# A change to a kernel

A Trainium2 kernel in Tile for eight cores. Each change is traced through the code before it is run; then its result is given, and at the end why.

## The inputs

From the reference program:

~~~python
kernel_name = 'mk_hybrid_d1_jaxref_r4_ee0142'
~~~

The reference program's inputs, by name, type and shape, before any split over the cores:

~~~text
L0_attn_a_batch: bfloat16 [2, 2048, 256]
L0_attn_a_W_qkv: bfloat16 [256, 768]
L0_attn_a_u_qkv: bfloat16 [768]
L0_attn_a_sigma_qkv: bfloat16 [1]
L0_attn_a_W_proj: bfloat16 [256, 256]
L0_attn_a_u_proj: bfloat16 [256]
L0_attn_a_sigma_proj: bfloat16 [1]
L0_attn_b_W1: bfloat16 [256, 256]
L0_attn_b_b1: bfloat16 [256]
L0_attn_b_W2: bfloat16 [16, 256]
L0_attn_b_b2: bfloat16 [16]
L0_attn_b_W3: bfloat16 [16, 256]
L0_attn_b_b3: bfloat16 [16]
L0_attn_b_A: bfloat16 [256, 16]
L0_ffn_gate_w: bfloat16 [8, 256]
L0_ffn_gate_b: bfloat16 [8]
L0_ffn_w1: bfloat16 [8, 256, 256]
L0_ffn_b1: bfloat16 [8, 256]
L0_ffn_w3: bfloat16 [8, 256, 256]
L0_ffn_b3: bfloat16 [8, 256]
L0_ffn_w2: bfloat16 [8, 256, 256]
L0_ffn_b2: bfloat16 [8, 256]
L0_ffn_ws1: bfloat16 [512, 256]
L0_ffn_bs1: bfloat16 [512]
L0_ffn_ws3: bfloat16 [512, 256]
L0_ffn_bs3: bfloat16 [512]
L0_ffn_ws2: bfloat16 [256, 512]
L0_ffn_bs2: bfloat16 [256]
~~~

## The kernel

This version passes the check below.

~~~python
from contextlib import ExitStack
import concourse.bass as bass
from concourse import mybir
from concourse.mybir import ActivationFunctionType as AF
from concourse.mybir import AluOpType as ALU
BF = mybir.dt.bfloat16
F32 = mybir.dt.float32
FH = mybir.dt.float16
PX = "L0_"
def input_shard_spec():
    return {"L0_attn_a_batch": ("core_a", None, None)}
def bcast(ap, axis, n):
    shape = list(ap.shape)
    new = ap.unsqueeze(axis)
    return new.to_broadcast(shape[:axis] + [n] + shape[axis:])
def kernel(tc, ins, outs):
    nc = tc.nc
    out = outs[0]
    I = {k[3:]: v for k, v in ins.items()}
    es = ExitStack()
    with es:
        const = es.enter_context(tc.sbuf_pool(name="const", bufs=1))
        wk = es.enter_context(tc.sbuf_pool(name="wk", bufs=2))
        pp = es.enter_context(tc.sbuf_pool(name="pp", bufs=4))
        psS = es.enter_context(tc.psum_pool(name="psS", bufs=2))
        psA = es.enter_context(tc.psum_pool(name="psA", bufs=1))
        psB = es.enter_context(tc.psum_pool(name="psB", bufs=2))
        psY = es.enter_context(tc.psum_pool(name="psY", bufs=1))
        jreg = nc.sync.partition_id() % 4
        x = I["attn_a_batch"]
        xb = const.tile([128, 16, 256], BF, name="xb")
        xo = const.tile([128, 4, 256], BF, name="xo")
        xv = x[0].rearrange("(t p) d -> p t d", p=128)
        nc.sync.dma_start(out=xb[:, 0:4, :], in_=xv[:, 0:4, :])
        xov = x[0].rearrange("(s i j) d -> j i s d", j=4, i=128)
        nc.sync.dma_start(out=xo[:], in_=xov[bass.ds(jreg, 1)].rearrange("o i s d -> (o i) s d"))
        wqkv = const.tile([128, 2, 768], BF, name="wqkv")
        nc.scalar.dma_start(out=wqkv[:], in_=I["attn_a_W_qkv"][:, :].rearrange("(k p) n -> p k n", p=128))
        for b in range(1, 4):
            nc.sync.dma_start(out=xb[:, 4 * b : 4 * b + 4, :], in_=xv[:, 4 * b : 4 * b + 4, :])
        uq = const.tile([128, 768], BF, name="uq")
        nc.scalar.dma_start(out=uq[:], in_=I["attn_a_u_qkv"][None, :].to_broadcast([128, 768]))
        wproj = const.tile([128, 2, 256], BF, name="wproj")
        nc.sync.dma_start(out=wproj[:], in_=I["attn_a_W_proj"][:, :].rearrange("(k p) n -> p k n", p=128))
        up = const.tile([128, 256], BF, name="up")
        nc.sync.dma_start(out=up[:], in_=I["attn_a_u_proj"][None, :].to_broadcast([128, 256]))
        sg = const.tile([128, 2], BF, name="sg")
        nc.sync.dma_start(out=sg[:, 0:1], in_=I["attn_a_sigma_qkv"][None, :].to_broadcast([128, 1]))
        nc.sync.dma_start(out=sg[:, 1:2], in_=I["attn_a_sigma_proj"][None, :].to_broadcast([128, 1]))
        n1 = const.tile([128, 20, 256], BF, name="n1")
        n3 = const.tile([128, 20, 256], BF, name="n3")
        n2 = const.tile([128, 8, 2, 256], BF, name="n2")
        n2s = const.tile([128, 2, 512], BF, name="n2s")
        nS = const.tile([128, 2, 256], BF, name="nS")
        nBC = const.tile([32, 256], BF, name="nBC")
        nG = const.tile([8, 256], BF, name="nG")
        brow = const.tile([48, 128], BF, name="brow")
        b2a = const.tile([9, 256], BF, name="b2a")
        bBC = const.tile([32, 1], BF, name="bBC")
        bG = const.tile([8, 1], BF, name="bG")
        nc.gpsimd.dma_start(out=brow[0:16, :], in_=I["ffn_b1"][:, :].rearrange("e (m p) -> (e m) p", p=128))
        nc.gpsimd.dma_start(out=brow[16:20, :], in_=I["ffn_bs1"][:].rearrange("(m p) -> m p", p=128))
        nc.gpsimd.dma_start(out=brow[20:36, :], in_=I["ffn_b3"][:, :].rearrange("e (m p) -> (e m) p", p=128))
        nc.gpsimd.dma_start(out=brow[36:40, :], in_=I["ffn_bs3"][:].rearrange("(m p) -> m p", p=128))
        nc.gpsimd.dma_start(out=brow[40:42, :], in_=I["attn_b_b1"][:].rearrange("(m p) -> m p", p=128))
        w1v = I["ffn_w1"][:, :, :].rearrange("e (m p) d -> p (e m) d", p=128)
        w3v = I["ffn_w3"][:, :, :].rearrange("e (m p) d -> p (e m) d", p=128)
        w2v = I["ffn_w2"][:, :, :].rearrange("e (m p) d -> p e m d", p=128)
        nc.gpsimd.dma_start(out=n1[:, 16:20, :], in_=I["ffn_ws1"][:, :].rearrange("(m p) d -> p m d", p=128))
        nc.gpsimd.dma_start(out=n3[:, 16:20, :], in_=I["ffn_ws3"][:, :].rearrange("(m p) d -> p m d", p=128))
        nc.gpsimd.dma_start(out=n2s[:], in_=I["ffn_ws2"][:, :].rearrange("(m p) d -> p m d", p=128))
        nc.gpsimd.dma_start(out=nG[:], in_=I["ffn_gate_w"][:, :])
        nc.gpsimd.dma_start(out=bG[:], in_=I["ffn_gate_b"][:].rearrange("(p o) -> p o", o=1))
        for g in range(2):
            nc.sync.dma_start(out=n1[:, 8 * g : 8 * g + 8, :], in_=w1v[:, 8 * g : 8 * g + 8, :])
            nc.sync.dma_start(out=n3[:, 8 * g : 8 * g + 8, :], in_=w3v[:, 8 * g : 8 * g + 8, :])
            nc.sync.dma_start(out=n2[:, 4 * g : 4 * g + 4], in_=w2v[:, 4 * g : 4 * g + 4])
        nc.gpsimd.dma_start(out=nS[:], in_=I["attn_b_W1"][:, :].rearrange("(m p) d -> p m d", p=128))
        nc.gpsimd.dma_start(out=nBC[0:16, :], in_=I["attn_b_W2"][:, :])
        nc.gpsimd.dma_start(out=nBC[16:32, :], in_=I["attn_b_W3"][:, :])
        nc.gpsimd.dma_start(out=bBC[0:16, :], in_=I["attn_b_b2"][:].rearrange("(p o) -> p o", o=1))
        nc.gpsimd.dma_start(out=bBC[16:32, :], in_=I["attn_b_b3"][:].rearrange("(p o) -> p o", o=1))
        nc.gpsimd.dma_start(out=b2a[0:8, :], in_=I["ffn_b2"][:, :])
        nc.gpsimd.dma_start(out=b2a[8:9, :], in_=I["ffn_bs2"][None, :])
        idf = const.tile([128, 128], F32, name="idf")
        ident = const.tile([128, 128], BF, name="ident")
        hident = const.tile([128, 128], FH, name="hident")
        identh = const.tile([128, 128], FH, name="identh")
        nc.gpsimd.memset(idf[:], 1.0)
        nc.gpsimd.affine_select(out=idf[:], in_=idf[:], pattern=[[1, 128]], compare_op=ALU.is_equal, fill=0.0, base=0, channel_multiplier=-1)
        nc.vector.tensor_copy(ident[:], idf[:])
        nc.vector.tensor_scalar_mul(hident[:], idf[:], 0.5)
        nc.vector.tensor_copy(identh[:], idf[:])
        ones = const.tile([128, 128], F32, name="ones")
        nc.vector.memset(ones[:], 1.0)
        mhalf = const.tile([128, 4], F32, name="mhalf")
        nc.vector.memset(mhalf[:], -0.5)
        phalf = const.tile([128, 1], F32, name="phalf")
        nc.vector.memset(phalf[:], 0.5)
        hm = const.tile([128, 8], F32, name="hm")
        nc.gpsimd.memset(hm[:], 1.0)
        nc.gpsimd.affine_select(out=hm[:], in_=hm[:], pattern=[[-16, 8]], compare_op=ALU.is_ge, fill=0.0, base=0, channel_multiplier=1)
        nc.gpsimd.affine_select(out=hm[:], in_=hm[:], pattern=[[16, 8]], compare_op=ALU.is_ge, fill=0.0, base=15, channel_multiplier=-1)
        mk4 = const.tile([128, 4, 32], BF, name="mk4")
        nc.gpsimd.memset(mk4[:], 1.0)
        nc.gpsimd.affine_select(out=mk4[:], in_=mk4[:], pattern=[[1, 4], [4, 32]], compare_op=ALU.is_ge, fill=0.0, base=0, channel_multiplier=-1)
        mask = const.tile([128, 32], BF, name="mask")
        jg = nc.gpsimd.partition_id() % 4
        nc.gpsimd.tensor_copy(mask[:], mk4[:, bass.ds(jg, 1), :].rearrange("p o i -> p (o i)"))
        def spectral(w, u, n):
            v = const.tile([128, 2], F32, name="spv%d" % n)
            vb = const.tile([128, 2], BF, name="spvb%d" % n)
            junk = wk.tile([128, n], F32, name="spj%d" % n, bufs=1)
            for k in range(2):
                nc.vector.tensor_tensor_reduce(out=junk[:], in0=w[:, k, :], in1=u[:], scale=1.0, scalar=0.0, op0=ALU.mult, op1=ALU.add, accum_out=v[:, k : k + 1])
            nc.vector.tensor_copy(vb[:], v[:])
            m = n // 128
            pw = psB.tile([128, 8], F32, name="pw", tag="b")
            for c in range(m):
                for k in range(2):
                    nc.tensor.matmul(pw[:, c : c + 1], lhsT=w[:, k, 128 * c : 128 * c + 128], rhs=vb[:, k : k + 1], start=(k == 0), stop=(k == 1))
            cols = const.tile([128, 2], F32, name="spc%d" % n)
            sq = wk.tile([128, 8], F32, name="spsq", bufs=1)
            wv = wk.tile([128, 8], F32, name="spwv", bufs=1)
            nc.vector.tensor_copy(wv[:, 0:m], pw[:, 0:m])
            nc.vector.tensor_tensor_reduce(out=sq[:, 0:m], in0=wv[:, 0:m], in1=wv[:, 0:m], scale=1.0, scalar=0.0, op0=ALU.mult, op1=ALU.add, accum_out=cols[:, 0:1])
            nc.vector.tensor_tensor_reduce(out=sq[:, 0:2], in0=vb[:], in1=vb[:], scale=1.0, scalar=0.0, op0=ALU.mult, op1=ALU.add, accum_out=cols[:, 1:2])
            pc = psB.tile([128, 2], F32, name="pc", tag="b")
            nc.tensor.matmul(pc[:], lhsT=ones[:], rhs=cols[:], start=True, stop=True)
            tot = const.tile([128, 2], F32, name="spt%d" % n)
            nc.vector.tensor_copy(tot[:], pc[:])
            rr = const.tile([128, 1], F32, name="spr%d" % n)
            nc.vector.reciprocal(rr[:], tot[:, 0:1])
            nc.vector.tensor_mul(rr[:], rr[:], tot[:, 1:2])
            return rr
        sgf = const.tile([128, 2], F32, name="sgf")
        nc.vector.tensor_copy(sgf[:], sg[:])
        rq = spectral(wqkv, uq, 768)
        qs = const.tile([128, 1], F32, name="qs")
        nc.vector.tensor_mul(qs[:], sgf[:, 0:1], sgf[:, 0:1])
        nc.vector.tensor_mul(qs[:], qs[:], rq[:])
        hms = const.tile([128, 8], F32, name="hms")
        nc.vector.tensor_scalar(out=hms[:], in0=hm[:], scalar1=qs[:], scalar2=0.25, op0=ALU.mult, op1=ALU.mult)
        def ln_stats(srcs, nt):
            mv = wk.tile([128, 4, 2], F32, name="mv", bufs=4)
            ve = wk.tile([128, 4], F32, name="ve", bufs=4)
            rs = wk.tile([128, 4], F32, name="rs", bufs=4)
            for t in range(nt):
                st = wk.tile([128, 6], F32, name="st", bufs=4)
                nc.vector.bn_stats(out=st[:], in_=srcs[t])
                nc.vector.bn_aggr(out=mv[:, t, :], in_=st[:])
            nc.vector.tensor_scalar_add(ve[:, 0:nt], mv[:, 0:nt, 1], 1e-5)
            nc.gpsimd.tensor_tensor(out=rs[:, 0:nt], in0=ve[:, 0:nt], in1=mhalf[:, 0:nt], op=ALU.pow)
            return mv, rs
        def norm(dst, src, mv, rs, t):
            nc.vector.tensor_scalar(out=dst, in0=src, scalar1=mv[:, t, 0:1], scalar2=rs[:, t : t + 1], op0=ALU.subtract, op1=ALU.mult)
        def ln_block(src, dstT):
            mv, rs = ln_stats([src[:, t, :] for t in range(4)], 4)
            pt = psB.tile([128, 2, 4, 128], BF, name="pt", tag="b")
            for t in range(4):
                xn = wk.tile([128, 256], BF, name="xn", bufs=4)
                norm(xn[:], src[:, t, :], mv, rs, t)
                for k in range(2):
                    nc.tensor.transpose(pt[:, k, t, :], xn[:, 128 * k : 128 * k + 128], ident[:])
            nc.vector.tensor_copy(dstT, pt[:].rearrange("p k t i -> p k (t i)"))
        xnT = const.tile([128, 2, 2048], BF, name="xnT")
        xoT = const.tile([128, 2, 512], BF, name="xoT")
        KT = const.tile([128, 2, 2048], BF, name="KT")
        V = const.tile([128, 16, 16, 18], BF, name="V")
        QB = const.tile([128, 2, 8, 512], BF, name="QB")
        nc.gpsimd.memset(V[:, :, :, 16:17], 1.0)
        def kv_block(b):
            ln_block(xb[:, 4 * b : 4 * b + 4, :], xnT[:, :, 512 * b : 512 * b + 512])
            for m in range(2):
                pk = psB.tile([128, 512], F32, name="pk", tag="b")
                for k in range(2):
                    nc.tensor.matmul(pk[:], lhsT=wqkv[:, k, 256 + 128 * m : 384 + 128 * m], rhs=xnT[:, k, 512 * b : 512 * b + 512], start=(k == 0), stop=(k == 1))
                nc.scalar.copy(KT[:, m, 512 * b : 512 * b + 512], pk[:])
            for t2 in range(2):
                pv = psB.tile([128, 2, 256], F32, name="pv", tag="b")
                for t in range(2):
                    tt = 4 * b + 2 * t2 + t
                    for k in range(2):
                        nc.tensor.matmul(pv[:, t, :], lhsT=xnT[:, k, 128 * tt : 128 * tt + 128], rhs=wqkv[:, k, 512:768], start=(k == 0), stop=(k == 1))
                tt = 4 * b + 2 * t2
                for t in range(2):
                    nc.vector.tensor_copy(V[:, tt + t, :, 0:16], pv[:, t, :].rearrange("p (h d) -> p h d", d=16))
        def q_all():
            ln_block(xo, xoT[:])
            for m in range(2):
                pq = psB.tile([128, 512], F32, name="pq", tag="b")
                for k in range(2):
                    nc.tensor.matmul(pq[:], lhsT=wqkv[:, k, 128 * m : 128 * m + 128], rhs=xoT[:, k, :], start=(k == 0), stop=(k == 1))
                qt = wk.tile([128, 512], BF, name="qt")
                nc.scalar.copy(qt[:], pq[:])
                for h in range(8):
                    nc.vector.tensor_scalar_mul(QB[:, m, h, :], qt[:], hms[:, h : h + 1])
        Pd = {}
        for mm in range(1, 4):
            for m in range(2):
                Pd[mm, m] = const.tile([128, 8, 128], BF, name="pd%d%d" % (mm, m))
                nc.gpsimd.memset(Pd[mm, m][:, :, 0 : 32 * mm], 0.0)
        def attention(s):
            acc = psA.tile([128, 16, 18], F32, name="acc")
            nc.vector.memset(acc[:], 0.0)
            nk = 4 * s + 4
            for kt in range(nk):
                diag = kt >= 4 * s
                mm = kt - 4 * s if diag else 0
                lo = 32 * mm
                w = 128 - lo
                for m in range(2):
                    S = psS.tile([128, 2, 512], F32, name="S")
                    for hf in range(2):
                        nc.tensor.matmul(
                            S[:, hf, 0 : 4 * w],
                            lhsT=KT[:, m, 128 * kt : 128 * kt + 128],
                            rhs=QB[:, m, 4 * hf : 4 * hf + 4, 128 * s + lo : 128 * s + 128],
                            start=True,
                            stop=True,
                        )
                    P = Pd[mm, m] if lo else pp.tile([128, 8, 128], BF, name="P")
                    nc.scalar.activation(
                        out=P[:, :, lo:128].rearrange("p (a b) i -> p a b i", a=2),
                        in_=S[:, :, 0 : 4 * w].rearrange("p a (b i) -> p a b i", b=4),
                        func=AF.Exp,
                    )
                    if diag:
                        nc.gpsimd.tensor_tensor(out=P[:, :, lo : lo + 32], in0=P[:, :, lo : lo + 32], in1=bcast(mask[:], 1, 8), op=ALU.mult)
                    for h in range(8):
                        nc.tensor.matmul(acc[:, 8 * m + h, 0:17], lhsT=P[:, h, :], rhs=V[:, kt, 8 * m + h, 0:17], start=False, stop=(kt == nk - 1), skip_group_check=True)
            return acc
        rp = spectral(wproj, up, 256)
        cpr = const.tile([128, 1], F32, name="cpr")
        rqp = const.tile([128, 1], F32, name="rqp")
        nc.vector.tensor_mul(rqp[:], rq[:], rp[:])
        nc.gpsimd.tensor_tensor(out=rqp[:], in0=rqp[:], in1=phalf[:], op=ALU.pow)
        nc.vector.tensor_mul(cpr[:], sgf[:, 0:1], sgf[:, 1:2])
        nc.vector.tensor_mul(cpr[:], cpr[:], rqp[:])
        upT = const.tile([128, 10, 2, 512], FH, name="upT")
        dnT = const.tile([128, 10, 2, 256], BF, name="dnT")
        sT = const.tile([128, 2, 288], FH, name="sT")
        gT_w = const.tile([128, 2, 8], FH, name="gT_w")
        def prep_bias():
            pb = psB.tile([128, 48], BF, name="pb", tag="b")
            nc.tensor.transpose(pb[:, 0:42], brow[0:42, :], ident[0:42, 0:42])
            bc = const.tile([128, 42], BF, name="bc")
            nc.vector.tensor_copy(bc[:], pb[:, 0:42])
            return bc
        def center(nat, bias, np_=128):
            c = wk.tile([128, 256], FH, name="cen", bufs=6)
            nc.vector.tensor_scalar(out=c[0:np_, 0:255], in0=nat[:, 0:255], scalar1=nat[:, 255:256], scalar2=None, op0=ALU.subtract)
            nc.vector.tensor_copy(c[0:np_, 255:256], bias)
            return c
        def prep_unit(u, bc):
            pt = psB.tile([128, 2, 4, 128], FH, name="ptw", tag="b")
            for ab, nat in enumerate((n1, n3)):
                for m in range(2):
                    i = 2 * u + m
                    cn = center(nat[:, i, :], bc[:, 20 * ab + i : 20 * ab + i + 1])
                    for k in range(2):
                        nc.tensor.transpose(pt[:, k, 2 * ab + m, :], cn[:, 128 * k : 128 * k + 128], identh[:])
            nc.vector.tensor_copy(upT[:, u, :, :], pt[:].rearrange("p k m i -> p k (m i)"))
            pd = psB.tile([128, 2, 2, 128], BF, name="pdw", tag="b")
            for mi in range(2):
                for md in range(2):
                    src = n2[:, u, md, 128 * mi : 128 * mi + 128] if u < 8 else n2s[:, md, 256 * (u - 8) + 128 * mi : 256 * (u - 8) + 128 * mi + 128]
                    nc.tensor.transpose(pd[:, mi, md, :], src, ident[:])
            if u < 8:
                nc.vector.tensor_copy(dnT[:, u, :, :], pd[:].rearrange("p a b i -> p a (b i)"))
            else:
                nc.vector.tensor_scalar_mul(dnT[:, u, :, :], pd[:].rearrange("p a b i -> p a (b i)"), 0.5)
        def prep_small(bc):
            cg = center(nG, bG[:], 8)
            pg = psB.tile([128, 2, 8], FH, name="pg", tag="b")
            for k in range(2):
                nc.tensor.transpose(pg[:, k, :], cg[0:8, 128 * k : 128 * k + 128], identh[0:8, 0:8])
            nc.vector.tensor_copy(gT_w[:], pg[:])
            ps = psB.tile([128, 2, 288], FH, name="pss", tag="b")
            for m in range(2):
                cs = center(nS[:, m, :], bc[:, 40 + m : 41 + m])
                for k in range(2):
                    nc.tensor.transpose(ps[:, k, 128 * m : 128 * m + 128], cs[:, 128 * k : 128 * k + 128], identh[:])
            cb = center(nBC, bBC[:], 32)
            for k in range(2):
                nc.tensor.transpose(ps[:, k, 256:288], cb[0:32, 128 * k : 128 * k + 128], identh[0:32, 0:32])
            nc.vector.tensor_copy(sT[:], ps[:])
        xf = const.tile([128, 4, 256], F32, name="xf")
        xa_bufs = []
        for i in range(4):
            t = const.tile([128, 256], FH, name="xa%d" % i)
            nc.vector.memset(t[:, 255:256], 1.0)
            xa_bufs.append(t)
        l_bufs, g_bufs = [], []
        for i in range(2):
            t = const.tile([128, 16], F32, name="lg%d" % i)
            nc.vector.memset(t[:], -3.0e38)
            l_bufs.append(t)
            t = const.tile([128, 16], FH, name="gg%d" % i)
            nc.vector.memset(t[:], 1.0)
            g_bufs.append(t)
        cnt = {"xa": 0, "g": 0}
        def ln_aug(xs):
            mv, rs = ln_stats([xs], 1)
            xa = xa_bufs[cnt["xa"] % 4]
            cnt["xa"] += 1
            norm(xa[:, 0:255], xs[:, 0:255], mv, rs, 0)
            pt = psB.tile([128, 2, 128], FH, name="pta", tag="b")
            for k in range(2):
                nc.tensor.transpose(pt[:, k, :], xa[:, 128 * k : 128 * k + 128], identh[:])
            xT = wk.tile([128, 2, 128], FH, name="xT", bufs=3)
            nc.vector.tensor_copy(xT[:], pt[:])
            return xT, mv, rs
        def proj(s, acc):
            rd = wk.tile([128, 16, 1], F32, name="rd")
            nc.vector.reciprocal(rd[:], acc[:, :, 16:17])
            A = wk.tile([128, 16, 16], BF, name="A")
            nc.vector.tensor_tensor(out=A[:], in0=acc[:, :, 0:16], in1=rd[:].to_broadcast([128, 16, 16]), op=ALU.mult)
            Af = A[:].rearrange("p h d -> p (h d)")
            pt = psB.tile([128, 2, 128], BF, name="ptA", tag="b")
            for k in range(2):
                nc.tensor.transpose(pt[:, k, :], Af[:, 128 * k : 128 * k + 128], ident[:])
            AT = wk.tile([128, 2, 128], BF, name="AT")
            nc.vector.tensor_copy(AT[:], pt[:])
            po = psB.tile([128, 256], F32, name="po", tag="b")
            for k in range(2):
                nc.tensor.matmul(po[:], lhsT=AT[:, k, :], rhs=wproj[:, k, :], start=(k == 0), stop=(k == 1))
            nc.vector.scalar_tensor_tensor(out=xf[:, s, :], in0=po[:], scalar=cpr[:], in1=xo[:, s, :], op0=ALU.mult, op1=ALU.add)
        def moe(s, dst):
            xs = xf[:, s, :]
            xT, _, _ = ln_aug(xs)
            py = psY.tile([128, 512], F32, name="py")
            pl = psB.tile([128, 8], F32, name="pl", tag="b")
            for k in range(2):
                nc.tensor.matmul(pl[:], lhsT=xT[:, k, :], rhs=gT_w[:, k, :], start=(k == 0), stop=(k == 1))
            i = cnt["g"] % 2
            cnt["g"] += 1
            lg, gg = l_bufs[i], g_bufs[i]
            nc.vector.tensor_copy(lg[:, 0:8], pl[:])
            m8 = wk.tile([128, 8], F32, name="m8")
            nc.vector.max(out=m8[:], in_=lg[:, 0:8])
            ls = wk.tile([128, 8], F32, name="ls")
            nc.vector.tensor_scalar(out=ls[:], in0=lg[:, 0:8], scalar1=m8[:, 0:1], scalar2=None, op0=ALU.subtract)
            ee = wk.tile([128, 8], F32, name="ee")
            sm = wk.tile([128, 1], F32, name="sm")
            nc.scalar.activation(out=ee[:], in_=ls[:], func=AF.Exp, accum_out=sm[:])
            nc.vector.memset(m8[:, 2:8], -3.0e38)
            lr = wk.tile([128, 16], F32, name="lr")
            nc.vector.match_replace(out=lr[:], in_to_replace=m8[:], in_values=lg[:], imm_value=-3.2e38)
            sel = wk.tile([128, 8], F32, name="sel")
            nc.vector.tensor_tensor(out=sel[:], in0=lr[:, 0:8], in1=lg[:, 0:8], op=ALU.not_equal)
            rsm = wk.tile([128, 1], F32, name="rsm")
            nc.vector.reciprocal(rsm[:], sm[:])
            nc.vector.scalar_tensor_tensor(out=gg[:, 0:8], in0=ee[:], scalar=rsm[:], in1=sel[:], op0=ALU.mult, op1=ALU.mult)
            def up_unit(u):
                ab = psB.tile([128, 2, 256], F32, name="ab", tag="b")
                for a in range(2):
                    for m in range(2):
                        c = 256 * a + 128 * m
                        for k in range(2):
                            nc.tensor.matmul(ab[:, a, 128 * m : 128 * m + 128], lhsT=upT[:, u, k, c : c + 128], rhs=xT[:, k, :], start=(k == 0), stop=(k == 1))
                t = wk.tile([128, 256], FH, name="t", bufs=3)
                nc.scalar.activation(out=t[:], in_=ab[:, 0, :], func=AF.Tanh, scale=0.5)
                p1 = wk.tile([128, 256], FH, name="p1", bufs=3)
                nc.vector.scalar_tensor_tensor(out=p1[:], in0=t[:], scalar=1.0, in1=ab[:, 0, :], op0=ALU.add, op1=ALU.mult)
                p2 = wk.tile([128, 2, 128], FH, name="p2", bufs=3)
                nc.vector.tensor_tensor(out=p2[:].rearrange("p a b -> p (a b)"), in0=p1[:], in1=ab[:, 1, :], op=ALU.mult)
                return p2
            def down(u, uu, first, last):
                for m in range(2):
                    nc.tensor.matmul(py[:, 0:256], lhsT=uu[:, m, :], rhs=dnT[:, u, m, :], start=first and m == 0, stop=last and m == 1)
            for u in (8, 9):
                down(u, up_unit(u), u == 8, False)
            G = wk.tile([128, 8, 128], FH, name="G")
            for e4 in range(2):
                pg = psB.tile([128, 4, 128], F32, name="pgb", tag="b")
                for e in range(4):
                    ee_ = 4 * e4 + e
                    nc.tensor.matmul(pg[:, e, :], lhsT=gg[:, ee_ : ee_ + 1].to_broadcast([128, 128]), rhs=hident[:], start=True, stop=True)
                nc.scalar.copy(G[:, 4 * e4 : 4 * e4 + 4, :], pg[:])
            pgt = psB.tile([16, 128], FH, name="pgt", tag="b")
            nc.tensor.transpose(pgt[:], gg[:], identh[:])
            gt = wk.tile([16, 128], FH, name="gt")
            nc.vector.tensor_copy(gt[:], pgt[:])
            nc.tensor.matmul(py[:, 0:256], lhsT=gt[0:9, :], rhs=b2a[:], start=False, stop=False)
            for u in range(8):
                p2 = up_unit(u)
                uu = wk.tile([128, 2, 128], FH, name="uu", bufs=3)
                nc.gpsimd.tensor_tensor(out=uu[:], in0=p2[:], in1=bcast(G[:, u, :], 1, 2), op=ALU.mult)
                down(u, uu, False, u == 7)
            nc.vector.tensor_tensor(out=dst, in0=xs, in1=py[:, 0:256], op=ALU.add)
        def ssm(s):
            xs = xf[:, s, :]
            xT, mv, rs = ln_aug(xs)
            xn = wk.tile([128, 256], F32, name="xnf")
            norm(xn[:], xs, mv, rs, 0)
            pz = psB.tile([128, 288], F32, name="pz", tag="b")
            for k in range(2):
                nc.tensor.matmul(pz[:], lhsT=xT[:, k, :], rhs=sT[:, k, :], start=(k == 0), stop=(k == 1))
            sp = wk.tile([128, 256], F32, name="sp")
            nc.scalar.activation(out=sp[:], in_=pz[:, 0:256], func=AF.Softplus)
            bs = wk.tile([128, 32], F32, name="bs")
            nc.vector.tensor_copy(bs[:], pz[:, 256:288])
            bj = wk.tile([128, 16], F32, name="bj")
            bcs = wk.tile([128, 1], F32, name="bcs")
            nc.vector.tensor_tensor_reduce(out=bj[:], in0=bs[:, 0:16], in1=bs[:, 16:32], scale=1.0, scalar=0.0, op0=ALU.mult, op1=ALU.add, accum_out=bcs[:])
            nc.vector.scalar_tensor_tensor(out=xn[:], in0=xn[:], scalar=bcs[:], in1=sp[:], op0=ALU.mult, op1=ALU.mult)
            nc.vector.tensor_add(xs, xs, xn[:])
        xsend = const.tile([128, 4, 256], BF, name="xsend")
        every = [const.tile([128, 8, 256], BF, name="every%d" % s) for s in range(4)]
        outv = out[:, :, :].rearrange("b (s i j) d -> s b i j d", j=4, i=128)
        kv_block(0)
        q_all()
        accs = {}
        accs[0] = attention(0)
        kv_block(1)
        bc = prep_bias()
        prep_small(bc)
        for u in (8, 9, 0, 1, 2, 3, 4, 5, 6, 7):
            prep_unit(u, bc)
        kv_block(2)
        kv_block(3)
        with tc.collective(replica_groups=[list(range(8))], shared_outs=[e[:] for e in every], sems=4) as cc:
            proj(0, accs[0])
            def post(s):
                moe(s, xf[:, s, :])
                ssm(s)
                moe(s, xsend[:, s, :])
                cc.remote_dma_broadcast_einops(every[s][:], xsend[:, s, :], remote_sem=cc.sems[s], repeat="R p c -> S p R c")
            for s in range(1, 4):
                accs[s] = attention(s)
                proj(s, accs[s])
                post(s - 1)
            post(3)
            for s in range(4):
                cc.wait_inc(cc.sems[s], 16, acquire=[every[s][:]])
                for b in range(2):
                    nc.sync.dma_start(out=outv[s, b], in_=every[s][:, 4 * b : 4 * b + 4, :])
~~~

## The check

Each version is built for the chip and then run in the instruction-level simulator with its race detector on. The run must end, and the outputs must be finite and agree with the reference within bounds. A version can fail by a data race, a semaphore race, a deadlock, NaN or inf, wrong values, a read of memory that it has not written, or a refusal by the build. The simulator fills memory that was never written with NaN and refuses most reads of bytes that still belong to an earlier tile. Tile gives a tile its slot at its first write; tiles of one tag take their slots in the order in which the code first writes them, while other ready work may be reordered; a deadlock over slots is found when the kernel is built.

## Change 1, to the kernel above

~~~diff
--- before.py
+++ after.py
@@ -8,7 +8,15 @@
 FH = mybir.dt.float16
 PX = "L0_"
 def input_shard_spec():
-    return {"L0_attn_a_batch": ("core_a", None, None)}
+    every = ("core_a", "core_b", "hbm")
+    spec = {PX + "attn_a_batch": ("core_a", None, None)}
+    for n in ("w1", "w2", "w3"):
+        spec[PX + "ffn_" + n] = (every, None, None)
+    for n in ("ffn_b1", "ffn_b3", "ffn_ws1", "ffn_ws3", "ffn_ws2", "attn_b_W1"):
+        spec[PX + n] = (every, None)
+    for n in ("ffn_bs1", "ffn_bs3", "attn_b_b1"):
+        spec[PX + n] = (every,)
+    return spec
 def bcast(ap, axis, n):
     shape = list(ap.shape)
     new = ap.unsqueeze(axis)
@@ -22,9 +30,8 @@
         const = es.enter_context(tc.sbuf_pool(name="const", bufs=1))
         wk = es.enter_context(tc.sbuf_pool(name="wk", bufs=2))
         pp = es.enter_context(tc.sbuf_pool(name="pp", bufs=4))
-        psS = es.enter_context(tc.psum_pool(name="psS", bufs=2))
         psA = es.enter_context(tc.psum_pool(name="psA", bufs=1))
-        psB = es.enter_context(tc.psum_pool(name="psB", bufs=2))
+        psB = es.enter_context(tc.psum_pool(name="psB", bufs=6))
         psY = es.enter_context(tc.psum_pool(name="psY", bufs=1))
         jreg = nc.sync.partition_id() % 4
         x = I["attn_a_batch"]
@@ -36,10 +43,38 @@
         nc.sync.dma_start(out=xo[:], in_=xov[bass.ds(jreg, 1)].rearrange("o i s d -> (o i) s d"))
         wqkv = const.tile([128, 2, 768], BF, name="wqkv")
         nc.scalar.dma_start(out=wqkv[:], in_=I["attn_a_W_qkv"][:, :].rearrange("(k p) n -> p k n", p=128))
+        uq = const.tile([128, 768], BF, name="uq")
+        nc.scalar.dma_start(out=uq[:], in_=I["attn_a_u_qkv"][None, :].to_broadcast([128, 768]))
         for b in range(1, 4):
             nc.sync.dma_start(out=xb[:, 4 * b : 4 * b + 4, :], in_=xv[:, 4 * b : 4 * b + 4, :])
-        uq = const.tile([128, 768], BF, name="uq")
-        nc.scalar.dma_start(out=uq[:], in_=I["attn_a_u_qkv"][None, :].to_broadcast([128, 768]))
+        nat = const.tile([128, 6, 256], BF, name="nat")
+        bc = const.tile([128, 6], BF, name="bc")
+        n2 = const.tile([128, 2, 256], BF, name="n2")
+        n2s = const.tile([32, 512], BF, name="n2s")
+        b2a = const.tile([9, 256], BF, name="b2a")
+        nc.scalar.dma_start(out=nat[:, 0:2, :], in_=I["ffn_w1"][0].rearrange("(m p) d -> p m d", p=128))
+        nc.scalar.dma_start(out=nat[:, 2:4, :], in_=I["ffn_w3"][0].rearrange("(m p) d -> p m d", p=128))
+        nc.scalar.dma_start(out=n2[:], in_=I["ffn_w2"][0].rearrange("(m p) d -> p m d", p=128))
+        nc.vector.memset(bc[:], 0.0)
+        nc.vector.memset(nat[:, 5, :], 0.0)
+        for eng, dst, src in (
+            (nc.gpsimd, nat[0:64, 4, :], I["ffn_ws1"][:, :]),
+            (nc.gpsimd, nat[64:128, 4, :], I["ffn_ws3"][:, :]),
+            (nc.gpsimd, n2s[:], I["ffn_ws2"][:, :]),
+            (nc.gpsimd, nat[0:32, 5, :], I["attn_b_W1"][:, :]),
+            (nc.sync, nat[32:48, 5, :], I["attn_b_W2"][:, :]),
+            (nc.sync, nat[48:64, 5, :], I["attn_b_W3"][:, :]),
+            (nc.sync, nat[64:72, 5, :], I["ffn_gate_w"][:, :]),
+            (nc.gpsimd, bc[:, 0:2], I["ffn_b1"][0].rearrange("(m p) -> p m", p=128)),
+            (nc.gpsimd, bc[:, 2:4], I["ffn_b3"][0].rearrange("(m p) -> p m", p=128)),
+            (nc.gpsimd, bc[0:64, 4:5], I["ffn_bs1"][:].rearrange("(p o) -> p o", o=1)),
+            (nc.gpsimd, bc[64:128, 4:5], I["ffn_bs3"][:].rearrange("(p o) -> p o", o=1)),
+            (nc.sync, bc[0:32, 5:6], I["attn_b_b1"][:].rearrange("(p o) -> p o", o=1)),
+            (nc.sync, bc[32:48, 5:6], I["attn_b_b2"][:].rearrange("(p o) -> p o", o=1)),
+            (nc.sync, bc[48:64, 5:6], I["attn_b_b3"][:].rearrange("(p o) -> p o", o=1)),
+            (nc.sync, bc[64:72, 5:6], I["ffn_gate_b"][:].rearrange("(p o) -> p o", o=1)),
+        ):
+            eng.dma_start(out=dst, in_=src)
         wproj = const.tile([128, 2, 256], BF, name="wproj")
         nc.sync.dma_start(out=wproj[:], in_=I["attn_a_W_proj"][:, :].rearrange("(k p) n -> p k n", p=128))
         up = const.tile([128, 256], BF, name="up")
@@ -47,41 +82,8 @@
         sg = const.tile([128, 2], BF, name="sg")
         nc.sync.dma_start(out=sg[:, 0:1], in_=I["attn_a_sigma_qkv"][None, :].to_broadcast([128, 1]))
         nc.sync.dma_start(out=sg[:, 1:2], in_=I["attn_a_sigma_proj"][None, :].to_broadcast([128, 1]))
-        n1 = const.tile([128, 20, 256], BF, name="n1")
-        n3 = const.tile([128, 20, 256], BF, name="n3")
-        n2 = const.tile([128, 8, 2, 256], BF, name="n2")
-        n2s = const.tile([128, 2, 512], BF, name="n2s")
-        nS = const.tile([128, 2, 256], BF, name="nS")
-        nBC = const.tile([32, 256], BF, name="nBC")
-        nG = const.tile([8, 256], BF, name="nG")
-        brow = const.tile([48, 128], BF, name="brow")
-        b2a = const.tile([9, 256], BF, name="b2a")
-        bBC = const.tile([32, 1], BF, name="bBC")
-        bG = const.tile([8, 1], BF, name="bG")
-        nc.gpsimd.dma_start(out=brow[0:16, :], in_=I["ffn_b1"][:, :].rearrange("e (m p) -> (e m) p", p=128))
-        nc.gpsimd.dma_start(out=brow[16:20, :], in_=I["ffn_bs1"][:].rearrange("(m p) -> m p", p=128))
-        nc.gpsimd.dma_start(out=brow[20:36, :], in_=I["ffn_b3"][:, :].rearrange("e (m p) -> (e m) p", p=128))
-        nc.gpsimd.dma_start(out=brow[36:40, :], in_=I["ffn_bs3"][:].rearrange("(m p) -> m p", p=128))
-        nc.gpsimd.dma_start(out=brow[40:42, :], in_=I["attn_b_b1"][:].rearrange("(m p) -> m p", p=128))
-        w1v = I["ffn_w1"][:, :, :].rearrange("e (m p) d -> p (e m) d", p=128)
-        w3v = I["ffn_w3"][:, :, :].rearrange("e (m p) d -> p (e m) d", p=128)
-        w2v = I["ffn_w2"][:, :, :].rearrange("e (m p) d -> p e m d", p=128)
-        nc.gpsimd.dma_start(out=n1[:, 16:20, :], in_=I["ffn_ws1"][:, :].rearrange("(m p) d -> p m d", p=128))
-        nc.gpsimd.dma_start(out=n3[:, 16:20, :], in_=I["ffn_ws3"][:, :].rearrange("(m p) d -> p m d", p=128))
-        nc.gpsimd.dma_start(out=n2s[:], in_=I["ffn_ws2"][:, :].rearrange("(m p) d -> p m d", p=128))
-        nc.gpsimd.dma_start(out=nG[:], in_=I["ffn_gate_w"][:, :])
-        nc.gpsimd.dma_start(out=bG[:], in_=I["ffn_gate_b"][:].rearrange("(p o) -> p o", o=1))
-        for g in range(2):
-            nc.sync.dma_start(out=n1[:, 8 * g : 8 * g + 8, :], in_=w1v[:, 8 * g : 8 * g + 8, :])
-            nc.sync.dma_start(out=n3[:, 8 * g : 8 * g + 8, :], in_=w3v[:, 8 * g : 8 * g + 8, :])
-            nc.sync.dma_start(out=n2[:, 4 * g : 4 * g + 4], in_=w2v[:, 4 * g : 4 * g + 4])
-        nc.gpsimd.dma_start(out=nS[:], in_=I["attn_b_W1"][:, :].rearrange("(m p) d -> p m d", p=128))
-        nc.gpsimd.dma_start(out=nBC[0:16, :], in_=I["attn_b_W2"][:, :])
-        nc.gpsimd.dma_start(out=nBC[16:32, :], in_=I["attn_b_W3"][:, :])
-        nc.gpsimd.dma_start(out=bBC[0:16, :], in_=I["attn_b_b2"][:].rearrange("(p o) -> p o", o=1))
-        nc.gpsimd.dma_start(out=bBC[16:32, :], in_=I["attn_b_b3"][:].rearrange("(p o) -> p o", o=1))
-        nc.gpsimd.dma_start(out=b2a[0:8, :], in_=I["ffn_b2"][:, :])
-        nc.gpsimd.dma_start(out=b2a[8:9, :], in_=I["ffn_bs2"][None, :])
+        nc.sync.dma_start(out=b2a[0:8, :], in_=I["ffn_b2"][:, :])
+        nc.sync.dma_start(out=b2a[8:9, :], in_=I["ffn_bs2"][None, :])
         idf = const.tile([128, 128], F32, name="idf")
         ident = const.tile([128, 128], BF, name="ident")
         hident = const.tile([128, 128], FH, name="hident")
@@ -201,7 +203,7 @@
                 Pd[mm, m] = const.tile([128, 8, 128], BF, name="pd%d%d" % (mm, m))
                 nc.gpsimd.memset(Pd[mm, m][:, :, 0 : 32 * mm], 0.0)
         def attention(s):
-            acc = psA.tile([128, 16, 18], F32, name="acc")
+            acc = psA.tile([128, 16, 18], F32, name="acc", tag="acc")
             nc.vector.memset(acc[:], 0.0)
             nk = 4 * s + 4
             for kt in range(nk):
@@ -210,21 +212,17 @@
                 lo = 32 * mm
                 w = 128 - lo
                 for m in range(2):
-                    S = psS.tile([128, 2, 512], F32, name="S")
+                    P = Pd[mm, m] if lo else pp.tile([128, 8, 128], BF, name="P")
                     for hf in range(2):
+                        S = psB.tile([128, 512], F32, name="S", tag="b")
                         nc.tensor.matmul(
-                            S[:, hf, 0 : 4 * w],
+                            S[:, 0 : 4 * w],
                             lhsT=KT[:, m, 128 * kt : 128 * kt + 128],
                             rhs=QB[:, m, 4 * hf : 4 * hf + 4, 128 * s + lo : 128 * s + 128],
                             start=True,
                             stop=True,
                         )
-                    P = Pd[mm, m] if lo else pp.tile([128, 8, 128], BF, name="P")
-                    nc.scalar.activation(
-                        out=P[:, :, lo:128].rearrange("p (a b) i -> p a b i", a=2),
-                        in_=S[:, :, 0 : 4 * w].rearrange("p a (b i) -> p a b i", b=4),
-                        func=AF.Exp,
-                    )
+                        nc.scalar.activation(out=P[:, 4 * hf : 4 * hf + 4, lo:128], in_=S[:, 0 : 4 * w].rearrange("p (b i) -> p b i", b=4), func=AF.Exp)
                     if diag:
                         nc.gpsimd.tensor_tensor(out=P[:, :, lo : lo + 32], in0=P[:, :, lo : lo + 32], in1=bcast(mask[:], 1, 8), op=ALU.mult)
                     for h in range(8):
@@ -237,54 +235,48 @@
         nc.gpsimd.tensor_tensor(out=rqp[:], in0=rqp[:], in1=phalf[:], op=ALU.pow)
         nc.vector.tensor_mul(cpr[:], sgf[:, 0:1], sgf[:, 1:2])
         nc.vector.tensor_mul(cpr[:], cpr[:], rqp[:])
-        upT = const.tile([128, 10, 2, 512], FH, name="upT")
-        dnT = const.tile([128, 10, 2, 256], BF, name="dnT")
-        sT = const.tile([128, 2, 288], FH, name="sT")
-        gT_w = const.tile([128, 2, 8], FH, name="gT_w")
-        def prep_bias():
-            pb = psB.tile([128, 48], BF, name="pb", tag="b")
-            nc.tensor.transpose(pb[:, 0:42], brow[0:42, :], ident[0:42, 0:42])
-            bc = const.tile([128, 42], BF, name="bc")
-            nc.vector.tensor_copy(bc[:], pb[:, 0:42])
-            return bc
-        def center(nat, bias, np_=128):
-            c = wk.tile([128, 256], FH, name="cen", bufs=6)
-            nc.vector.tensor_scalar(out=c[0:np_, 0:255], in0=nat[:, 0:255], scalar1=nat[:, 255:256], scalar2=None, op0=ALU.subtract)
-            nc.vector.tensor_copy(c[0:np_, 255:256], bias)
-            return c
-        def prep_unit(u, bc):
+        NPK = 1984
+        pk = const.tile([128, NPK], FH, name="pk")
+        W = const.tile([128, 8, NPK], FH, name="W")
+        loc = const.tile([128, 2, 40], FH, name="loc")
+        def prep_weights():
+            cen = const.tile([128, 6, 256], FH, name="cen")
+            for i in range(6):
+                nc.vector.tensor_scalar(out=cen[:, i, 0:255], in0=nat[:, i, 0:255], scalar1=nat[:, i, 255:256], scalar2=None, op0=ALU.subtract)
+            nc.vector.tensor_copy(cen[:, :, 255:256], bc[:].unsqueeze(2))
             pt = psB.tile([128, 2, 4, 128], FH, name="ptw", tag="b")
-            for ab, nat in enumerate((n1, n3)):
-                for m in range(2):
-                    i = 2 * u + m
-                    cn = center(nat[:, i, :], bc[:, 20 * ab + i : 20 * ab + i + 1])
-                    for k in range(2):
-                        nc.tensor.transpose(pt[:, k, 2 * ab + m, :], cn[:, 128 * k : 128 * k + 128], identh[:])
-            nc.vector.tensor_copy(upT[:, u, :, :], pt[:].rearrange("p k m i -> p k (m i)"))
+            for i in range(4):
+                for k in range(2):
+                    nc.tensor.transpose(pt[:, k, i, :], cen[:, i, 128 * k : 128 * k + 128], identh[:])
+            nc.vector.tensor_copy(pk[:, 0:1024], pt[:].rearrange("p k i c -> p (k i c)"))
+            pt2 = psB.tile([128, 2, 2, 128], FH, name="ptw2", tag="b")
+            for i in range(2):
+                for k in range(2):
+                    nc.tensor.transpose(pt2[:, i, k, :], cen[:, 4 + i, 128 * k : 128 * k + 128], identh[:])
+            nc.vector.tensor_copy(pk[:, 1536:1792], pt2[:, 0].rearrange("p k c -> p (k c)"))
+            nc.vector.tensor_copy(pk[:, 1920:1984].rearrange("p (k c) -> p k c", k=2), pt2[:, 1, :, 0:32])
+            nc.vector.tensor_copy(loc[:], pt2[:, 1, :, 32:72])
             pd = psB.tile([128, 2, 2, 128], BF, name="pdw", tag="b")
             for mi in range(2):
                 for md in range(2):
-                    src = n2[:, u, md, 128 * mi : 128 * mi + 128] if u < 8 else n2s[:, md, 256 * (u - 8) + 128 * mi : 256 * (u - 8) + 128 * mi + 128]
-                    nc.tensor.transpose(pd[:, mi, md, :], src, ident[:])
+                    nc.tensor.transpose(pd[:, mi, md, :], n2[:, md, 128 * mi : 128 * mi + 128], ident[:])
+            nc.vector.tensor_copy(pk[:, 1024:1536], pd[:].rearrange("p a b i -> p (a b i)"))
+            pds = psB.tile([128, 4, 32], BF, name="pds", tag="b")
+            for c in range(4):
+                nc.tensor.transpose(pds[:, c, :], n2s[:, 128 * c : 128 * c + 128], ident[0:32, 0:32])
+            nc.vector.tensor_scalar_mul(pk[:, 1792:1920], pds[:].rearrange("p c o -> p (c o)"), 0.5)
+        def up_w(u, a, m, k):
             if u < 8:
-                nc.vector.tensor_copy(dnT[:, u, :, :], pd[:].rearrange("p a b i -> p a (b i)"))
-            else:
-                nc.vector.tensor_scalar_mul(dnT[:, u, :, :], pd[:].rearrange("p a b i -> p a (b i)"), 0.5)
-        def prep_small(bc):
-            cg = center(nG, bG[:], 8)
-            pg = psB.tile([128, 2, 8], FH, name="pg", tag="b")
-            for k in range(2):
-                nc.tensor.transpose(pg[:, k, :], cg[0:8, 128 * k : 128 * k + 128], identh[0:8, 0:8])
-            nc.vector.tensor_copy(gT_w[:], pg[:])
-            ps = psB.tile([128, 2, 288], FH, name="pss", tag="b")
-            for m in range(2):
-                cs = center(nS[:, m, :], bc[:, 40 + m : 41 + m])
-                for k in range(2):
-                    nc.tensor.transpose(ps[:, k, 128 * m : 128 * m + 128], cs[:, 128 * k : 128 * k + 128], identh[:])
-            cb = center(nBC, bBC[:], 32)
-            for k in range(2):
-                nc.tensor.transpose(ps[:, k, 256:288], cb[0:32, 128 * k : 128 * k + 128], identh[0:32, 0:32])
-            nc.vector.tensor_copy(sT[:], ps[:])
+                c = 512 * k + 256 * a + 128 * m
+                return W[:, u, c : c + 128]
+            r = 2 * (2 * (u - 8) + m)
+            c = 1536 + 128 * k + 64 * a
+            return W[:, r : r + 2, c : c + 64]
+        def down_w(u, m):
+            if u < 8:
+                return W[:, u, 1024 + 256 * m : 1280 + 256 * m]
+            c = 1792 + 32 * (2 * (u - 8) + m)
+            return W[:, :, c : c + 32]
         xf = const.tile([128, 4, 256], F32, name="xf")
         xa_bufs = []
         for i in range(4):
@@ -329,10 +321,10 @@
         def moe(s, dst):
             xs = xf[:, s, :]
             xT, _, _ = ln_aug(xs)
-            py = psY.tile([128, 512], F32, name="py")
+            py = psY.tile([128, 512], F32, name="py") if s < 3 else psA.tile([128, 512], F32, name="py3", tag="acc")
             pl = psB.tile([128, 8], F32, name="pl", tag="b")
             for k in range(2):
-                nc.tensor.matmul(pl[:], lhsT=xT[:, k, :], rhs=gT_w[:, k, :], start=(k == 0), stop=(k == 1))
+                nc.tensor.matmul(pl[:], lhsT=xT[:, k, :], rhs=loc[:, k, 32:40], start=(k == 0), stop=(k == 1))
             i = cnt["g"] % 2
             cnt["g"] += 1
             lg, gg = l_bufs[i], g_bufs[i]
@@ -356,9 +348,8 @@
                 ab = psB.tile([128, 2, 256], F32, name="ab", tag="b")
                 for a in range(2):
                     for m in range(2):
-                        c = 256 * a + 128 * m
                         for k in range(2):
-                            nc.tensor.matmul(ab[:, a, 128 * m : 128 * m + 128], lhsT=upT[:, u, k, c : c + 128], rhs=xT[:, k, :], start=(k == 0), stop=(k == 1))
+                            nc.tensor.matmul(ab[:, a, 128 * m : 128 * m + 128], lhsT=up_w(u, a, m, k), rhs=xT[:, k, :], start=(k == 0), stop=(k == 1))
                 t = wk.tile([128, 256], FH, name="t", bufs=3)
                 nc.scalar.activation(out=t[:], in_=ab[:, 0, :], func=AF.Tanh, scale=0.5)
                 p1 = wk.tile([128, 256], FH, name="p1", bufs=3)
@@ -368,7 +359,7 @@
                 return p2
             def down(u, uu, first, last):
                 for m in range(2):
-                    nc.tensor.matmul(py[:, 0:256], lhsT=uu[:, m, :], rhs=dnT[:, u, m, :], start=first and m == 0, stop=last and m == 1)
+                    nc.tensor.matmul(py[:, 0:256], lhsT=uu[:, m, :], rhs=down_w(u, m), start=first and m == 0, stop=last and m == 1)
             for u in (8, 9):
                 down(u, up_unit(u), u == 8, False)
             G = wk.tile([128, 8, 128], FH, name="G")
@@ -396,7 +387,9 @@
             norm(xn[:], xs, mv, rs, 0)
             pz = psB.tile([128, 288], F32, name="pz", tag="b")
             for k in range(2):
-                nc.tensor.matmul(pz[:], lhsT=xT[:, k, :], rhs=sT[:, k, :], start=(k == 0), stop=(k == 1))
+                nc.tensor.matmul(pz[:, 0:256], lhsT=xT[:, k, :], rhs=W[:, :, 1920 + 32 * k : 1952 + 32 * k], start=(k == 0), stop=(k == 1))
+            for k in range(2):
+                nc.tensor.matmul(pz[:, 256:288], lhsT=xT[:, k, :], rhs=loc[:, k, 0:32], start=(k == 0), stop=(k == 1))
             sp = wk.tile([128, 256], F32, name="sp")
             nc.scalar.activation(out=sp[:], in_=pz[:, 0:256], func=AF.Softplus)
             bs = wk.tile([128, 32], F32, name="bs")
@@ -409,30 +402,28 @@
         xsend = const.tile([128, 4, 256], BF, name="xsend")
         every = [const.tile([128, 8, 256], BF, name="every%d" % s) for s in range(4)]
         outv = out[:, :, :].rearrange("b (s i j) d -> s b i j d", j=4, i=128)
-        kv_block(0)
-        q_all()
-        accs = {}
-        accs[0] = attention(0)
-        kv_block(1)
-        bc = prep_bias()
-        prep_small(bc)
-        for u in (8, 9, 0, 1, 2, 3, 4, 5, 6, 7):
-            prep_unit(u, bc)
-        kv_block(2)
-        kv_block(3)
-        with tc.collective(replica_groups=[list(range(8))], shared_outs=[e[:] for e in every], sems=4) as cc:
-            proj(0, accs[0])
+        with tc.collective(replica_groups=[list(range(8))], shared_outs=[W[:]] + [e[:] for e in every], sems=5) as cc:
+            kv_block(0)
+            q_all()
+            prep_weights()
+            cc.remote_dma_broadcast_einops(W[:], pk[:], remote_sem=cc.sems[4], repeat="R p c -> S p R c")
+            cc.wait_inc(cc.sems[4], 16, acquire=[W[:]])
+            accs = {}
             def post(s):
                 moe(s, xf[:, s, :])
                 ssm(s)
                 moe(s, xsend[:, s, :])
                 cc.remote_dma_broadcast_einops(every[s][:], xsend[:, s, :], remote_sem=cc.sems[s], repeat="R p c -> S p R c")
-            for s in range(1, 4):
-                accs[s] = attention(s)
-                proj(s, accs[s])
-                post(s - 1)
-            post(3)
-            for s in range(4):
                 cc.wait_inc(cc.sems[s], 16, acquire=[every[s][:]])
                 for b in range(2):
                     nc.sync.dma_start(out=outv[s, b], in_=every[s][:, 4 * b : 4 * b + 4, :])
+            accs[0] = attention(0)
+            proj(0, accs[0])
+            kv_block(1)
+            kv_block(2)
+            kv_block(3)
+            for s in range(4):
+                if s < 3:
+                    accs[s + 1] = attention(s + 1)
+                    proj(s + 1, accs[s + 1])
+                post(s)
~~~

### Trace

1. Hunks in order.
 - `input_shard_spec`: nine more inputs are split over `("core_a", "core_b", "hbm")` on dim 0.
 - Pools: `psS` removed, `psB` goes from 2 to 6 buffers.
 - Loads: `uq` earlier; `n1/n3/nS/nBC/nG/brow/bBC/bG` replaced by `nat`, `bc`; `n2`, `n2s` shrink.
 - `attention`: `acc` gets `tag="acc"`; `S` becomes one bank per half in tag "b"; one Exp per half.
 - Prep: `upT/dnT/sT/gT_w` replaced by `pk`, `W`, `loc`, `prep_weights`, `up_w`, `down_w`.
 - `moe`: `py3` in `psA` for s=3; gate from `loc`; weights from `W`.
 - `ssm`: `pz` filled by two groups.
 - Main: the collective opens first, has 5 semaphores, broadcasts `W`; waits and output stores move into `post`.

2. Shard shapes. The old views fix full sizes: `ffn_w1` is [8,256,256], `ws1` [512,256], `ws2` [256,512], `W1` [256,256]. Eight shards give [1,256,256], [64,256], [32,512], [32,256]. Destinations `nat[:, 0:2]` (256 rows as 2x128), `nat[0:64,4]`, `n2s` [32,512] and `nat[0:32,5]` agree. `b1[0]` is 256, `bs1` 64, `b_b1` 32, which match the `bc` slices. Does shard number equal rank? `core_a` as the major axis agrees with `outv[s, b]` taking ranks 4b..4b+3 and with `partition_id() % 4` as the inner index. The order of `core_b` and `hbm` inside those four is not printed; it stays an unproved point.

3. PSUM space. `acc` is 16*18*4 = 1152 B, one bank; `py3` is 2048 B, one bank in the same slot. `psB` has 6 banks and its largest tiles (`pt`, `ptw`, `S`, `ab`) are 2048 B. `psY` has 1. The sum 1+6+1 is 8 banks, exactly the Trainium skill's PSUM page figure. SBUF gains `W` 31744 B and `pk` 3968 B, but loses `upT` 20480, `n1` and `n3` 20480 together and `dnT` 10240, so use falls.

4. First writes of the load tiles. `nat` rows 0-3 come whole from DMA; row 4 is filled by partitions 0-63 and 64-127. Row 5 is memset, then 0:32, 32:48, 48:64, 64:72 are loaded; the rest stays zero. `bc` is memset whole, then columns 0-3 whole, column 4 in halves, column 5 to partition 72. The memsets precede the DMAs in code and overlap them in tracked tiles, so each DMA waits. No NaN remains under `cen`: columns 0:255 from the six `tensor_scalar` calls, column 255 from `bc[:].unsqueeze(2)`, shape [128,6,1] on both sides.

5. The DMA `bc[:, 0:2]` from `"(m p) -> p m"` has a source last step of 128 elements. Is it refused? The Trainium skill's DMA page says a strided last dim lowers to one descriptor per element: 256 descriptors, far below a limit. It is described as slow, not wrong. A builder check against it is not visible; a small risk remains.

6. Packing. `ptw` flattened is `512*k + 128*i + c`, with i = w1m0, w1m1, w3m0, w3m1; `up_w` reads `512*k + 256*a + 128*m`, the same. `pd` is (mi, md, i) at 1024; `down_w` reads `1024 + 256*m`, the same order as the former `dnT[:, u, m]`. `pt2[:, 0]` goes to 1536 + 128k + c with ws1 in c<64 and ws3 above; `up_w` uses `+ 64*a`. For u=9, m=1, r = 6 and ranks 6,7 hold hidden rows 384..511, which is correct. `pds` goes to 1792+32c, c being the hidden block 0..3; `down_w(9,1)` reads c=3 from all 8 ranks, giving output 32R+o. The ssm part is 1920+32k. The pieces 0-1024-1536-1792-1920-1984 cover `pk` with no gap, so the send reads no unwritten byte.

7. Matmul operands. `W[:, r:r+2, c:c+64]` is [128,2,64] stationary, 128 columns, onto a [128,128] output. Is a two-step stationary legal? The skill's SBUF page gives an operand one start address and element steps after dim 0, up to 4-D; steps 1984 and 1 stay within the row. `down_w` gives [128,8,32] moving onto 256 columns, the same kind of shape as `QB[:, m, 4*hf:4*hf+4, ...]` onto a flat `S`. Types: `uu` and `W` both fp16. The 0.5 on shared down weights survives in `tensor_scalar_mul`.

8. Small weights. `loc` takes `pt2[:, 1, :, 32:72]`: W2 0:16, W3 16:32, gate 32:40. The ssm reads 0:32 and the gate 32:40, with biases b2, b3, gate_b in matching rows of `bc`. `pz` has two groups in one bank. The second `start` clears the bits of the whole bank, but both matmuls of the first group have been issued, and TensorE matmuls finish in program order. Data is not cleared, so columns 0:256 survive.

9. Attention. For mm=0, w=128 and each half writes 512 fp32, one bank, read by its own Exp into `P[:, 4*hf:4*hf+4, lo:128]`. For mm=3, w=32 and 128 columns are used; lo=96 and the memset of `Pd` covers 0:96. Both Exps precede the mask in code and touch the tracked `P`. The eight PV matmuls are unchanged.

10. Slots. Tag acc first writes: acc0, acc1, acc2, acc3, then py3 twice. Each next acc waits for the previous `proj`, whose reads depend on nothing later: `proj(s+1)` stands before `post(s)`. py3 starts after `proj(3)` and its second use follows the first `dst` add. In `psY` six `py` tiles follow one another, each last read by that add. Does tag "b" close a cycle? In `moe`, `pl`, `ab`, `pgb`, `pgt` are each evacuated without needing a later "b" tile; in `kv_block` and `prep_weights` likewise. No cycle found. py3's bank bits: `down(8)` starts with `start=True`, while later `acc` memsets do not follow it.

11. Collective. `W[:]` is in `shared_outs` and has no local writer. The send has the form of the passing one: `pk` [p,c] into [p,R,c]. Semaphores 0..4 exist with `sems=5`; each gets one broadcast and one wait for 16, the same count per eight-rank broadcast as before. Can a peer's later increments satisfy a wait? Each semaphore has one use, so no.

12. Cross-core waits. On every core the `W` send depends on loads and prep, and it precedes its wait. `post(s)` sends `every[s]`, then waits; a peer's send s depends only on waits of smaller s and sems[4]. Induction over s ends. `acquire=[W[:]]` orders every `W` read after arrival, and `acquire=[every[s][:]]` does the same for the stores. `pk` is not rewritten after the send, nor is `xsend[:, s]`, which has separate slices for s=0..3.

13. Weighing. No certain fault was found. The riskiest new access is the read of `W` filled by peers; `cc.wait_inc(cc.sems[4], 16, acquire=[W[:]])` closes it. The unproved points are the mesh axis order, which would give wrong values, and the strided bias load or nested spec, which could be refused. The index arithmetic agrees everywhere, so the forecast is that it passes.

Verdict before the run: it passes the check (chance of passing: 76 in 100).

### Result

The version was refused by the build.

~~~text
AssertionError: matmul: the stationary operand (lhsT) lowers to [[15872, 128], [1984, 2], [1, 64]], which must be a [K, M] pattern with exactly one free dimension (got 3 dims including the partition dim); slice or rearrange lhsT so its free dims merge (the compiler back end: "RHS AP can only have one free dimension")
~~~

## Why change 1 failed

Another version passed the same check. Against the failing version:

~~~diff
--- before.py
+++ after.py
@@ -238,6 +238,7 @@
         NPK = 1984
         pk = const.tile([128, NPK], FH, name="pk")
         W = const.tile([128, 8, NPK], FH, name="W")
+        Ws = const.tile([128, 4, 512], FH, name="Ws")
         loc = const.tile([128, 2, 40], FH, name="loc")
         def prep_weights():
             cen = const.tile([128, 6, 256], FH, name="cen")
@@ -269,9 +270,8 @@
             if u < 8:
                 c = 512 * k + 256 * a + 128 * m
                 return W[:, u, c : c + 128]
-            r = 2 * (2 * (u - 8) + m)
-            c = 1536 + 128 * k + 64 * a
-            return W[:, r : r + 2, c : c + 64]
+            c = 128 * (2 * (u - 8) + m)
+            return Ws[:, 2 * k + a, c : c + 128]
         def down_w(u, m):
             if u < 8:
                 return W[:, u, 1024 + 256 * m : 1280 + 256 * m]
@@ -408,6 +408,7 @@
             prep_weights()
             cc.remote_dma_broadcast_einops(W[:], pk[:], remote_sem=cc.sems[4], repeat="R p c -> S p R c")
             cc.wait_inc(cc.sems[4], 16, acquire=[W[:]])
+            nc.vector.tensor_copy(Ws[:].rearrange("p x (r c) -> p x r c", c=64), W[:, :, 1536:1792].rearrange("p r (x c) -> p x r c", c=64))
             accs = {}
             def post(s):
                 moe(s, xf[:, s, :])
~~~

The build stops at the stationary operand of the shared expert's up matmul. For `u` of 8 or 9, `up_w` returns `W[:, r : r + 2, c : c + 64]`, and `up_unit` passes it as `lhsT=up_w(u, a, m, k)`.

`W` is `[128, 8, NPK]` with `NPK = 1984`, so a partition row is 8 * 1984 = 15872 elements. The slice takes two ranks 1984 apart and 64 adjacent columns. That is the printed pattern `[[15872, 128], [1984, 2], [1, 64]]`. The two free dims would merge only if the outer step were 64, and it is 1984. The rule comes from the message: `lhsT` must have exactly one free dimension.

`W[:, u, c : c + 128]` for `u < 8` is one contiguous run and meets the rule.

The repair adds `Ws`, `[128, 4, 512]`, and one `tensor_copy` after the `W` wait that moves `W[:, :, 1536:1792]` from order r, x, c to x, r, c. With x = `2 * k + a`, the 8 * 64 hidden columns of one x become 512 adjacent elements. `Ws[:, 2 * k + a, c : c + 128]` then has one free dimension. Block c = 128 * (2 * (u - 8) + m) holds ranks r and r + 1, so the values are the ones intended. This cures the fault.

On a chip. The build refuses this version, so no program exists and nothing reaches a chip.

The trace in hindsight. Step 7 asked the right question, "Is a two-step stationary legal?", and closed it wrongly. It used the SBUF page's general 4-D operand layout, then compared `down_w` with `QB[:, m, 4 * hf : 4 * hf + 4, ...]`. Both of those are `rhs`, the moving operand, so they say nothing about `lhsT`. No matmul of the passing kernel gives `lhsT` two free dims that cannot merge: `wqkv[:, k, ...]`, `KT[:, m, ...]`, `upT[:, u, k, c : c + 128]` and `P[:, h, :]` are single runs. That showed the new form had no precedent, though the exact limit is stated only by the message.

Step 1 miscounted: the spec loops add 3 + 6 + 3 = 12 inputs, not nine. Step 11's count of 16 is right, since each of the eight senders adds 2. Step 12 makes send s depend on the waits of smaller s, but by default `cc.wait_inc` executes nothing and holds no engine: later accesses to the buffers in `acquire=` wait for the count. Its conclusion that the waits end is not affected.

To carry over. When weights are repacked and then sliced for a plain matmul (no `perf_mode=DoubleRow`), work out the steps of `lhsT` separately from `rhs`: the stationary operand must merge into one free dimension, and a moving operand with several dims is no evidence for it.
